# A change to a kernel

A Trainium2 kernel in raw Bass. Each change is traced through the code before it is run; then its result is given, and at the end why.

## The inputs

The reference program's inputs, by name, type and shape:

~~~text
x: float32 [32, 96, 32, 32]
L0_conv_ln1_w: float32 [96]
L0_conv_ln1_b: float32 [96]
L0_conv_ln2_w: float32 [96]
L0_conv_ln2_b: float32 [96]
L0_conv_in_proj_w: float32 [384, 96]
L0_conv_conv_f_w: float32 [192, 1, 4]
L0_conv_conv_f_b: float32 [192]
L0_conv_xproj_f_w: float32 [38, 192]
L0_conv_dtproj_f_w: float32 [192, 6]
L0_conv_dtproj_f_b: float32 [192]
L0_conv_A_f_log: float32 [192, 16]
L0_conv_D_f: float32 [192]
L0_conv_conv_b_w: float32 [192, 1, 4]
L0_conv_conv_b_b: float32 [192]
L0_conv_xproj_b_w: float32 [38, 192]
L0_conv_dtproj_b_w: float32 [192, 6]
L0_conv_dtproj_b_b: float32 [192]
L0_conv_A_b_log: float32 [192, 16]
L0_conv_D_b: float32 [192]
L0_conv_out_proj_w: float32 [96, 192]
L0_conv_dw1_w: float32 [96, 1, 3, 3, 3]
L0_conv_dw1_b: float32 [96]
L0_conv_pw1_w: float32 [384, 96]
L0_conv_pw1_b: float32 [384]
L0_conv_dw2_w: float32 [384, 1, 3, 3, 3]
L0_conv_dw2_b: float32 [384]
L0_conv_pw2_w: float32 [96, 384]
L0_conv_pw2_b: float32 [96]
L1_conv_W_in: float32 [96, 384]
L1_conv_b_in: float32 [384]
L1_conv_w_dw: float32 [192, 1, 3, 3]
L1_conv_b_dw: float32 [192]
L1_conv_A_log: float32 [768, 16]
L1_conv_Dp: float32 [768]
L1_conv_W_x: float32 [768, 38]
L1_conv_W_delta: float32 [6, 768]
L1_conv_b_delta: float32 [768]
L1_conv_ln_g: float32 [192]
L1_conv_ln_b: float32 [192]
L1_conv_W_out: float32 [192, 96]
L2_attn_w1: float32 [192, 96]
L2_attn_bn1_gamma: float32 [192]
L2_attn_bn1_beta: float32 [192]
L2_attn_bn1_mean: float32 [192]
L2_attn_bn1_var: float32 [192]
L2_attn_r: float32 [192, 192]
L2_attn_i: float32 [192, 192]
L2_attn_rb: float32 [192]
L2_attn_ib: float32 [192]
L2_attn_w2: float32 [96, 192]
L2_attn_bn2_gamma: float32 [96]
L2_attn_bn2_beta: float32 [96]
L2_attn_bn2_mean: float32 [96]
L2_attn_bn2_var: float32 [96]
L2_ffn_W1: float32 [384, 96]
L2_ffn_b1: float32 [384]
L2_ffn_W2: float32 [96, 384]
L2_ffn_b2: float32 [96]
L3_attn_w1: float32 [192, 96]
L3_attn_bn1_gamma: float32 [192]
L3_attn_bn1_beta: float32 [192]
L3_attn_bn1_mean: float32 [192]
L3_attn_bn1_var: float32 [192]
L3_attn_r: float32 [192, 192]
L3_attn_i: float32 [192, 192]
L3_attn_rb: float32 [192]
L3_attn_ib: float32 [192]
L3_attn_w2: float32 [96, 192]
L3_attn_bn2_gamma: float32 [96]
L3_attn_bn2_beta: float32 [96]
L3_attn_bn2_mean: float32 [96]
L3_attn_bn2_var: float32 [96]
L3_ffn_W1: float32 [384, 96]
L3_ffn_b1: float32 [384]
L3_ffn_W2: float32 [96, 384]
L3_ffn_b2: float32 [96]
~~~

## The kernel

This version passes the check below. Parts that the changes do not touch are left out, as marked.

~~~python
from contextlib import ExitStack
import math
import numpy as np
import concourse.bass as bass
from concourse import mybir
F32 = mybir.dt.float32
F16 = mybir.dt.float16
BF16 = mybir.dt.bfloat16
F8 = mybir.dt.float8e5
I32 = mybir.dt.int32
ALU = mybir.AluOpType
ACT = mybir.ActivationFunctionType
AX = mybir.AxisListType
IMAGES, C, HW, SIDE = 32, 96, 1024, 32
HALF = 512
FRAMES = 8
SEQS = IMAGES // FRAMES
DI = 192
# ... lines 19 to 22 left out
HID = 384
PAD = 3
LEAD = 32
HALVES = (slice(0, HALF), slice(HALF, HW))
def nth(k):
    return k + 1 + LEAD
def one(ap, i):
    return ap[bass.ds(i, 1)].rearrange("a p n -> (a p) n")
# ... lines 31 to 53 left out
UNROLL = 4
def turns(eng, turn, before, after, unroll=UNROLL, count=IMAGES):
    for k in range(-before, count + after):
        turn(k, k % unroll)
def there(k, count=IMAGES):
    return not isinstance(k, int) or 0 <= k < count
def last(k):
    return min(k, IMAGES - 1) if isinstance(k, int) else k
# ... lines 62 to 76 left out
def l0_in_proj(nc, x, w, xmp, xns):
    with ExitStack() as stack:
        r = Room(nc, "l0in", stack)
        xin = r.sb("xin", [C, SEQS, HW])
        xc, sq = (r.sb(n, [C, 2, HW]) for n in ("xc", "sq")); xn = r.sb("xn", [C, SEQS, HW])
        out = r.sb("out", [128, 2, 2, HW])
        avg = r.sb("avg", [C, C]); lnw = r.sb("lnw", [C, 1]); lnb = r.sb("lnb", [C, 1])
        eps = r.sb("eps", [C, 1]); wt = r.sb("wt", [C, DI]); zero = r.sb("zero", [C, 2 * PAD])
        pm = r.ps("pm", [C, 2, HW]); pp = r.ps("pp", [128, 2, HW])
        s_w, s_pad = r.dma_sem("w"), r.dma_sem("pad")
        s_in = [r.dma_sem(f"in{s}") for s in range(SEQS)]
        s_out = [[r.dma_sem(f"out{p}{q}") for q in range(2)] for p in range(2)]
        s_xn = [r.dma_sem(f"xn{s}") for s in range(SEQS)]
        mean, cent, sqr, var, lnv, rstd, scl, xnd, proj, evac, evacd, const, passed = r.step_sems(
# ... lines 91 to 231 left out
        s_in = [r.dma_sem(f"in{p}") for p in range(2)]
# ... lines 233 to 237 left out
        const, taps, conv, silu, xd, dtc, btm, btc, dtm, absd, expd, lnd, sumd, dud, dutm, dutc, passed = r.step_sems(
            "const", "taps", "conv", "silu", "xd", "dtc", "btm", "btc", "dtm", "absd", "expd", "lnd", "sumd",
            "dud", "dutm", "dutc", "passed")
# ... lines 241 to 447 left out
def l0_out_proj(nc, x, ysf, ysb, xns, w, xm, n2):
    with ExitStack() as stack:
        r = Room(nc, "l0out", stack)
        yf, yb, z = (r.sb(n, [128, SEQS, 2, HW]) for n in ("yf", "yb", "z"))
        xin, zin = (r.sb(n, [C, SEQS, HW]) for n in ("xin", "zin")); wz = r.sb("wz", [C, DI])
        xo, xc, sq, xn = (r.sb(n, [C, 2, HW]) for n in ("xo", "xc", "sq", "xn"))
        avg = r.sb("avg", [C, C]); lnw = r.sb("lnw", [C, 1]); lnb = r.sb("lnb", [C, 1]); eps = r.sb("eps", [C, 1])
        wo = r.sb("wo", [128, 2, C])
        po = r.ps("po", [C, HW]); pm = r.ps("pm", [C, 2, HW]); pz = r.ps("pz", [128, HW])
        s_w = r.dma_sem("w")
        s_in = [r.dma_sem(f"in{s}") for s in range(SEQS)]
# ... lines 459 to 461 left out
        const, zeroed, wide, silu, ysum, gate, proj, resid, mean, cent, sqr, var, lnv, rstd, scl, xnd, passed = r.step_sems(
# ... lines 463 to 468 left out
        with nc.Block() as block:
# ... lines 470 to 538 left out
            def _(pe):
# ... lines 540 to 551 left out
                def turn(c, s):
# ... lines 553 to 559 left out
                    if there(k):
                        pe.wait_ge(sqr, nth(k))
                        average(s % 2, sq).then_inc(var, 1)
                    if there(k1):
                        pe.wait_ge(resid, nth(k1))
                        pe.wait_ge(lnv, nth(k1 - 2))
# ... lines 566 to 577 left out
            def _(act):
# ... lines 579 to 584 left out
                def turn(c, s):
# ... lines 586 to 592 left out
                    if there(k):
                        p = s % 2
                        act.wait_ge(var, nth(k))
                        act.activation(sq[:, p, :], pm[:, p, :], ACT.Ln, bias=eps[:, 0:1]).then_inc(lnv, 1)
                        act.wait_ge(lnv, nth(k))
                        act.activation(sq[:, p, :], sq[:, p, :], ACT.Exp, scale=-0.5).then_inc(rstd, 1)
# ... lines 599 to 601 left out
                    if there(k1):
                        p = s1 % 2
                        act.wait_ge(cent, nth(k1))
                        act.wait_ge(scl, nth(k1 - 2))
                        act.activation(sq[:, p, :], xc[:, p, :], ACT.Square).then_inc(sqr, 1)
                cycles(act, turn, 3)
def banded_conv(nc, stage, tile_of, frame_of, weights, bias, taps_w, steps, per_step, deep, func):
# ... lines 609 to 645 left out
    with ExitStack() as stack:
        r = Room(nc, stage, stack)
        xin = r.sb("xin", [128, 2, 32, T, SIDE])
# ... lines 649 to 665 left out
        zeroed, cleared, turned, mm, evac, back, first, made, added, tapd, merged, done = r.step_sems(
            "zeroed", "cleared", "turned", "mm", "evac", "back", "first", "made", "added", "tapd", "merged", "done")
# ... lines 668 to 686 left out
        with nc.Block() as block:
# ... lines 688 to 801 left out
            def _(act):
# ... lines 803 to 819 left out
                def evacuate(q):
                    u, n = q // 32, q % 32
                    c = in_order(u, n)
                    act.wait_ge(mm, nth(q | 1))
                    if q % GROUP == GROUP - 2:
                        load_weights(q // GROUP + SLOTS)
                    if n == 0 and u > 1:
                        act.wait_ge(back, nth(T * (u - 1) - 1))
                    if n == 16 and u:
                        act.wait_ge(back, nth(T * u - 1))
                    act.activation(stg[:, (2 * u + n // 16) % 3, n % 16, :, :].rearrange("p t y -> p (t y)"),
                                   pc[:, q // 2 % 4, q % 2, :, :, :].rearrange("p h v y -> p (h v y)"), func,
                                   bias=bt[:, u, c:c + 1]).then_inc(evac, 1)
# ... lines 833 to 850 left out
                def close(i, f):
                    act.wait_ge(merged, nth(i * FRAMES + f))
                    act.activation(sm[:, f % 2, :], sm[:, f % 2, :], func, bias=wt[:, i, 9 + 18 * deep:10 + 18 * deep]).then_inc(done, 1)
# ... lines 854 to 902 left out
            def _(dve):
                def turn_in(q):
                    if q < T * UNITS:
# ... lines 906 to 910 left out
                        dve.transpose(xin[:, u % 2, :, t, :].rearrange("p c y -> p y c"), pixels(of)).then_inc(turned, 1)
# ... lines 912 to 974 left out
def l0_expand(nc, g1, w, hid):
    TILES = HID // 128
    with ExitStack() as stack:
# ... lines 978 to 982 left out
        s_in = [r.dma_sem(f"in{s}") for s in range(2)]
        s_out = [r.dma_sem(f"out{t}") for t in range(TILES)]
        proj, evac = r.step_sems("proj", "evac")
        consts = [(wt[:, :], w["pw1"]), (bt[:, :], w["pw1_b"])]
        with nc.Block() as block:
            @block.sync
            def _(sp):
                load_all(sp, s_w, consts)
                for i in range(IMAGES // 2):
                    for s in range(2):
                        k = i * 2 + s
                        sp.wait_ge(proj, nth(k * TILES - 2 * TILES + TILES - 1))
                        sp.dma_start(g[:, s, :], one(g1, k)).then_inc(s_in[s], 16)
# ... lines 996 to 1009 left out
            def _(act):
                act.wait_ge(s_w, 16 * len(consts))
                for i in range(IMAGES // 2):
                    for s in range(2):
                        for t in range(TILES):
# ... lines 1015 to 1017 left out
                            act.activation(out[:, t, :], pp[:, (s * TILES + t) % 2, :], ACT.Identity,
                                           bias=bt[:, t:t + 1]).then_inc(evac, 1)
                            act.wait_ge(evac, nth(q))
                            act.dma_start(one(hid[:, t], i * 2 + s), out[:, t, :]).then_inc(s_out[t], 16)
                for t in range(TILES):
                    act.wait_ge(s_out[t], 16 * IMAGES)
def l1_in_proj(nc, g2, xm, w, x0, xx, zs):
    TILES = HID // 128
    with ExitStack() as stack:
# ... lines 1027 to 1032 left out
        po = r.ps("po", [C, HW]); pg, pv = (r.ps(n, [C, HALF]) for n in ("pg", "pv"))
        pp = r.ps("pp", [128, 2, HW])
        s_w = r.dma_sem("w")
        s_in = [r.dma_sem(f"in{s}") for s in range(2)]
        s_x = [r.dma_sem(f"x{s}") for s in range(2)]
        s_out = [r.dma_sem(f"out{q}") for q in range(4)]
        const, back, resid, summed, mean, neg, cent, sqd, var, lnv, rstd, xnd, proj, evac, evacd, passed = r.step_sems(
# ... lines 1040 to 1045 left out
        with nc.Block() as block:
            @block.sync
            def _(sp):
                load_all(sp, s_w, consts)
                def turn(k, s):
                    p = s % 2
                    if there(k + 3):
# ... lines 1053 to 1056 left out
                        sp.dma_start(xin[:, o, :], one(xm, k + 3)).then_inc(s_in[o], 16)
                    if there(k + 2):
                        sp.wait_ge(resid, nth(k + 2))
                        sp.sem_inc(passed, 1)
                        sp.dma_start(one(x0, k + 2), xo[:, p, :]).then_inc(s_x[p], 16)
                    if there(k):
                        for n, (done, dst, rows, q) in enumerate((
# ... lines 1064 to 1067 left out
                            sp.dma_start(one(dst, k), out[rows, q, :]).then_inc(s_out[n], 16)
# ... lines 1069 to 1074 left out
            def _(dve):
                dve.memset(eps[:, :], 1e-5).then_inc(const, 1)
                dve.wait_ge(s_w, ready)
                def turn(k, s):
                    p, o = s % 2, (s + 1) % 2
                    if there(k + 1):
# ... lines 1081 to 1085 left out
                        dve.tensor_scalar(xc[:, o, :], xo[:, o, :], stats[:, o, NEG:NEG + 1], None, ALU.add).then_inc(cent, 1)
# ... lines 1087 to 1098 left out
                    if there(k + 1):
                        dve.wait_ge(rstd, nth(k + 1))
                        dve.wait_ge(sqd, nth(k + 1))
                        dve.tensor_scalar(xc[:, o, :], xc[:, o, :], stats[:, o, RSTD:RSTD + 1], None, ALU.mult).then_inc(xnd, 1)
                turns(dve, turn, 2, 0, 2)
            @block.tensor
            def _(pe):
                pe.wait_ge(s_w, ready)
                def turn(k, s):
                    p, o = s % 2, (s + 1) % 2
                    def project(q):
                        pe.wait_ge(xnd, nth(k))
# ... lines 1111 to 1122 left out
                    if there(k + 1):
                        pe.wait_ge(sqd, nth(k + 1))
                        pe.wait_ge(lnv, nth(k))
                        pe.matmul(pv[:, 0:1], grp[:, :], stats[:, o, SS:SS + 1], start=True, stop=True).then_inc(var, 1)
                    if there(k + 2):
                        pe.wait_ge(s_in[p], (k + 2 - p) * 16 + 32)
                        pe.wait_ge(resid, nth(k + 1))
                        for hs in HALVES:
                            for t in range(TILES):
                                mm = pe.matmul(po[:, hs], w2[:, t, :], g[:, p, t, hs], start=(t == 0), stop=(t == TILES - 1))
# ... lines 1133 to 1139 left out
                turns(pe, turn, 2, 0, 2)
            @block.scalar
            def _(act):
                act.wait_ge(s_w, ready)
                act.wait_ge(const, nth(0))
                def gated(k, s, q, rows):
                    act.wait_ge(proj, nth(3 * k + q))
                    act.wait_ge(s_out[q + 1], k * 16)
                    act.activation(out[rows, q, :], pp[rows, (s + q) % 2, :], ACT.Silu, bias=bi[rows, q:q + 1]).then_inc(evac, 1)
                def turn(k, s):
                    p, o = s % 2, (s + 1) % 2
                    if there(k + 1):
                        act.wait_ge(cent, nth(k + 1))
                        act.wait_ge(var, nth(k - 1))
                        act.wait_ge(summed, nth(k + 1))
                        act.activation(sq[:, o, :], xc[:, o, :], ACT.Square, accum_out=stats[:, o, SS:SS + 1]).then_inc(sqd, 1)
                        act.preload_act_table_set("natural_log_exp_and_others")
                        act.wait_ge(var, nth(k + 1))
                        act.wait_ge(xnd, nth(k - 1))
                        act.activation(stats[:, o, LNV:LNV + 1], pv[:, 0:1], ACT.Ln, bias=eps[:, 0:1]).then_inc(lnv, 1)
                        act.wait_ge(lnv, nth(k + 1))
# ... lines 1161 to 1164 left out
                    if there(k + 2):
# ... lines 1166 to 1168 left out
                        act.activation(sq[:, p, :], xo[:, p, :], ACT.Copy, accum_out=stats[:, p, SUM:SUM + 1]).then_inc(summed, 1)
                    if there(k):
                        gated(k, s, 2, slice(0, 128))
                turns(act, turn, 2, 0, 2)
def l1_scan_inputs(nc, u1, w, dls, duts, bts, crows, ident):
# ... lines 1174 to 1177 left out
    with ExitStack() as stack:
# ... lines 1179 to 1190 left out
        s_in = [r.dma_sem(f"in{s}") for s in range(UNROLL)]
# ... lines 1192 to 1195 left out
        const, wsummed, xd, dtc, btm, btc, dtm, plus, absd, expd, lnd, sumd, dud, dutm, dutc, passed = r.step_sems(
            "const", "wsummed", "xd", "dtc", "btm", "btc", "dtm", "plus", "absd", "expd", "lnd", "sumd", "dud", "dutm",
            "dutc", "passed")
# ... lines 1199 to 1206 left out
        with nc.Block() as block:
            @block.sync
            def _(sp):
# ... lines 1210 to 1213 left out
                def turn(k, s):
                    for t in range(T):
                        m, v = back(k, t, 3)
                        if there(m):
                            sp.wait_ge(sumd, nth(T * m + v))
                            sp.sem_inc(passed, 1)
                            sp.dma_start(one(dls[:, v], m), dl[:, v, :]).then_inc(s_dl[v], 16)
                        m, v = back(k, t, 6)
                        if v % HT == HT - 1 and there(m):
# ... lines 1223 to 1225 left out
                            sp.dma_start(one(duts[:, g], m), dut[:, g, :, :].rearrange("p b c -> p (b c)"))\
                              .then_inc(s_du[g], 16)
                        if t == 3 and there(k + 1):
# ... lines 1229 to 1231 left out
                            sp.dma_start(one(crows, k + 1), dts[N:2 * N, p, :]).then_inc(s_c[p], 16)
# ... lines 1233 to 1236 left out
                        if t == 5 and there(k + 1):
# ... lines 1238 to 1240 left out
                            sp.dma_start(one(bts, k + 1), bt[:, p, :]).then_inc(s_bt[p], 16)
                for k in range(2):
                    load(k, k)
                turns(sp, turn, 1, 1)
# ... lines 1245 to 1251 left out
            def _(pool):
# ... lines 1253 to 1257 left out
                turns(pool, turn, 1, 1)
            @block.vector
            def _(dve):
# ... lines 1261 to 1284 left out
                turns(dve, turn, 1, 1)
            @block.tensor
            def _(pe):
# ... lines 1288 to 1290 left out
                def turn(k, s):
                    p = (s + 1) % 2
                    def project():
                        pe.wait_ge(s_in[(s + 1) % UNROLL], (k + 1 - (s + 1) % UNROLL) * (16 // UNROLL) + 16)
                        pe.wait_ge(btc, nth(k))
                        for hs in HALVES:
# ... lines 1297 to 1301 left out
                    def deltas(m, v):
                        pe.wait_ge(dtc, nth(m))
                        pe.wait_ge(absd, nth(T * m + v - 2))
                        for hs in HALVES:
# ... lines 1306 to 1332 left out
                turns(pe, turn, 1, 1)
            @block.scalar
            def _(act):
# ... lines 1336 to 1338 left out
                def turn(k, s):
# ... lines 1340 to 1346 left out
                    for t in range(T):
# ... lines 1348 to 1354 left out
                        if there(k):
# ... lines 1356 to 1360 left out
                            act.activation(ln[:, t % 3, :], ln[:, t % 3, :], ACT.Ln, bias=1.0).then_inc(lnd, 1)
# ... lines 1362 to 1367 left out
                turns(act, turn, 1, 1)
def l1_scans(nc, dls, u1, duts, bts, crows, ys, alog, skip, ident, s_sum):
# ... lines 1370 to 1379 left out
    with ExitStack() as stack:
# ... lines 1381 to 1395 left out
        s_in = [r.dma_sem(f"in{s}") for s in range(2)]
# ... lines 1397 to 1399 left out
        aexp, anegd, skipd, multlo, multhi, diagd, expd, trd, scan, begun, prodb, proda, yb, ya, zeroed, heldb, helda, backb, backa, finb, fina, passed = r.step_sems(
            "aexp", "aneg", "skipd", "multlo", "multhi", "diagd", "expd", "trd", "scan", "begun", "prodb", "proda", "yb", "ya", "zeroed", "heldb", "helda", "backb", "backa", "finb", "fina", "passed")
# ... lines 1402 to 1415 left out
        with nc.Block() as block:
            @block.sync
            def _(sp):
# ... lines 1419 to 1435 left out
                def store(b):
                    for j, rows, fin in ((1, slice(0, DHIGH), finb), (0, slice(0, DLOW), fina)):
                        sp.wait_ge(fin, nth(b))
                        sp.sem_inc(passed, 1)
                        sp.dma_start(one(ys[:, j, rows], b), yo[rows, j * HW:j * HW + HW]).then_inc(s_y[j], 16)
# ... lines 1441 to 1655 left out
def l1_out_proj(nc, x0, ys, zs, w, x1):
    with ExitStack() as stack:
# ... lines 1658 to 1660 left out
        yg, sq = (r.sb(n, [128, 2, 2, HW]) for n in ("yg", "sq"))
        rs = r.sb("rs", [128, 2, HW])
        xin = r.sb("xin", [C, UNROLL, HW]); xo = r.sb("xo", [C, 2, HW])
        avg = r.sb("avg", [128, 128]); lg = r.sb("lg", [128, 2]); lb = r.sb("lb", [128, 2]); eps = r.sb("eps", [128, 1])
        wo = r.sb("wo", [128, 2, C])
        pm, pv = (r.ps(n, [128, HW]) for n in ("pm", "pv")); po = r.ps("po", [C, HW])
        s_w = r.dma_sem("w")
        s_y, s_z, s_xin = ([r.dma_sem(f"{n}{v}") for v in range(UNROLL)] for n in ("y", "z", "xin"))
        s_x = [r.dma_sem(f"x{p}") for p in range(2)]
        const, zeroed, mean, cent, sqr, var, lnv, rstd, scl, gate, proj, resid, passed = r.step_sems(
            "const", "zeroed", "mean", "cent", "sqr", "var", "lnv", "rstd", "scl", "gate", "proj", "resid", "passed")
        consts = [(avg[:, :], w["avg192"]), (lg[:, :], w["ln_g"]), (lb[:, :], w["ln_b"]), (wo[:, 0, :], w["wo"][0:DLOW, :]),
# ... lines 1673 to 1675 left out
        with nc.Block() as block:
            @block.sync
            def _(sp):
                load_all(sp, s_w, consts)
                def load_y(k, v):
                    sp.dma_start(y[:, v, 0, :], one(ys[:, 0], k)).then_inc(s_y[v], 16)
                    sp.dma_start(y[0:DHIGH, v, 1, :], one(ys[:, 1, 0:DHIGH], k)).then_inc(s_y[v], 16)
                def load_z(k, v):
                    sp.dma_start(z[:, v, 0, :], one(zs[:, 0:DLOW, :], k)).then_inc(s_z[v], 16)
                    sp.dma_start(z[0:DHIGH, v, 1, :], one(zs[:, DLOW:DI, :], k)).then_inc(s_z[v], 16)
                def load_x(k, v):
                    sp.dma_start(xin[:, v, :], one(x0, k)).then_inc(s_xin[v], 16)
                def turn(k, s):
                    if there(k + 4):
                        sp.wait_ge(cent, nth(2 * k + 1))
# ... lines 1691 to 1700 left out
                    if there(k - 2):
                        sp.wait_ge(resid, nth(k - 2))
                        sp.sem_inc(passed, 1)
                        sp.dma_start(one(x1, k - 2), xo[:, s % 2, :]).then_inc(s_x[s % 2], 16)
# ... lines 1705 to 1710 left out
                turns(sp, turn, 0, 2)
# ... lines 1712 to 1714 left out
            def _(dve):
                dve.memset(y[DHIGH:128, :, 1, :], 0.0).then_inc(zeroed, 1)
                dve.memset(sq[DHIGH:128, :, 1, :], 0.0).then_inc(zeroed, 1)
                dve.memset(yg[DHIGH:128, :, 1, :], 0.0).then_inc(zeroed, 1)
                dve.memset(wo[DHIGH:128, 1, :], 0.0).then_inc(zeroed, 1)
                dve.memset(eps[:, :], 1e-5).then_inc(const, 1)
                dve.wait_ge(s_w, ready)
                def turn(k, s):
                    p = s % 2
                    if there(k - 2):
# ... lines 1725 to 1728 left out
                        dve.tensor_tensor(xo[:, p, :], xin[:, v, :], po[:, :], ALU.add).then_inc(resid, 1)
# ... lines 1730 to 1741 left out
                    if there(k + 2):
                        v = (s + 2) % UNROLL
                        dve.wait_ge(mean, nth(k + 2))
                        dve.wait_ge(sqr, nth(2 * (k - 2) + 1))
                        dve.wait_ge(scl, nth(2 * (k - 2) + 1))
                        for q, rows in parts:
                            dve.tensor_tensor(yc[rows, v, q, :], y[rows, v, q, :], pm[rows, :], ALU.subtract).then_inc(cent, 1)
                turns(dve, turn, 2, 2)
            @block.tensor
            def _(pe):
                pe.wait_ge(s_w, ready)
                pe.wait_ge(zeroed, nth(3))
                def product(target, weights, source):
                    for hs in HALVES:
# ... lines 1756 to 1758 left out
                def turn(k, s):
                    if there(k + 2):
                        v = (s + 2) % UNROLL
                        pe.wait_ge(s_y[v], (k + 2 - v) * 8 + 32)
                        pe.wait_ge(cent, nth(2 * (k + 1) + 1))
                        product(pm, lambda q: avg[:, :], lambda q, hs: y[:, v, q, hs]).then_inc(mean, 1)
                    if there(k + 1):
                        p = (s + 1) % 2
                        pe.wait_ge(sqr, nth(2 * (k + 1) + 1))
                        pe.wait_ge(lnv, nth(k))
                        product(pv, lambda q: avg[:, :], lambda q, hs: sq[:, p, q, hs]).then_inc(var, 1)
                    if there(k - 1):
# ... lines 1771 to 1773 left out
                        product(po, lambda q: wo[:, q, :], lambda q, hs: yg[:, o, q, hs]).then_inc(proj, 1)
                turns(pe, turn, 2, 2)
            @block.scalar
            def _(act):
                act.preload_act_table_set("natural_log_exp_and_others")
                act.wait_ge(const, nth(0))
                def turn(k, s):
                    if there(k + 2):
                        p, v = s % 2, (s + 2) % UNROLL
                        act.wait_ge(var, nth(k))
                        for q, rows in parts:
                            act.wait_ge(cent, nth(2 * (k + 2) + q))
                            act.activation(sq[rows, p, q, :], yc[rows, v, q, :], ACT.Square).then_inc(sqr, 1)
                    if there(k + 1):
                        o = (s + 1) % 2
                        act.wait_ge(var, nth(k + 1))
                        act.wait_ge(scl, nth(2 * (k - 1) + 1))
                        act.activation(rs[:, o, :], pv[:, :], ACT.Ln, bias=eps[:, 0:1]).then_inc(lnv, 1)
                        act.wait_ge(lnv, nth(k + 1))
                        act.activation(rs[:, o, :], rs[:, o, :], ACT.Exp, scale=-0.5).then_inc(rstd, 1)
                turns(act, turn, 2, 2)
def attention(nc, stage, t_in, w, t_out):
    H2 = 96
    QUARTER = HALF // 2
    TT = HALF // 128
    with ExitStack() as stack:
        r = Room(nc, stage, stack)
        xin = r.sb("xin", [C, UNROLL, HW])
        xc, sq, xo, xr = (r.sb(n, [C, 2, HW]) for n in ("xc", "sq", "xo", "xr"))
# ... lines 1803 to 1815 left out
        avg = r.sb("avg", [C, C]); eps = r.sb("eps", [C, 1])
# ... lines 1817 to 1820 left out
        pm = r.ps("pm", [C, HW]); ph = r.ps("ph", [128, 2, HALF]); px = r.ps("px", [H2, 2, TT, 2, 128])
        s_w = r.dma_sem("w")
        s_in = [r.dma_sem(f"in{s}") for s in range(UNROLL)]
        s_x = [r.dma_sem(f"x{s}") for s in range(2)]
        s_xr = [r.dma_sem(f"xr{s}") for s in range(2)]
        (const, setup, mean, cent, sqr, var, lnv, rstd, xnd, hmm, hev, diff, quad, spin, dft, reads, fold, fixed, gmm, gev, inv,
         bnd, even, odd, whole, resid, passed) = r.step_sems(
            "const", "setup", "mean", "cent", "sqr", "var", "lnv", "rstd", "xnd", "hmm", "hev", "diff", "quad", "spin", "dft",
            "reads", "fold", "fixed", "gmm", "gev", "inv", "bnd", "even", "odd", "whole", "resid", "passed")
        consts = [(avg[:, :], w["avg"]), (w1[:, :], w["w1"]), (w2[:, :, :], w["w2"]), (pick[:, :, :], w["pick"]),
# ... lines 1831 to 1838 left out
        with nc.Block() as block:
            @block.sync
            def _(sp):
                load_all(sp, s_w, consts)
                def load(k, s):
                    sp.dma_start(xin[:, s % UNROLL, :], one(t_in, k)).then_inc(s_in[s % UNROLL], 16)
                def turn(k, s):
                    if there(k + 4):
                        sp.wait_ge(cent, nth(k))
# ... lines 1848 to 1850 left out
                    if there(k - 3):
                        sp.wait_ge(resid, nth(k - 3))
                        sp.sem_inc(passed, 1)
                        sp.dma_start(one(t_out, k - 3), xo[:, p, :]).then_inc(s_x[p], 16)
                    if there(k - 1):
                        sp.dma_start(xr[:, p, :], one(t_in, k - 1)).then_inc(s_xr[p], 16)
# ... lines 1857 to 1860 left out
                turns(sp, turn, 0, 3)
# ... lines 1862 to 1864 left out
            def _(act):
                act.wait_ge(const, nth(1))
                act.wait_ge(s_w, ready)
                act.activation(row[:, 0, :], bn1[:, VAR, :], ACT.Ln, bias=eps[0:1, 0:1]).then_inc(setup, 1)
                act.activation(col[:, 0:1], bn2[:, VAR:VAR + 1], ACT.Ln, bias=eps[:, 0:1]).then_inc(setup, 1)
# ... lines 1870 to 1879 left out
                def turn(k, s):
                    for g in range(2):
                        relu(k + 1, s + 1, g)
                    if there(k - 3):
                        act.wait_ge(inv, nth(k - 3))
                        act.wait_ge(resid, nth(k - 4))
                        act.activation(yv[:, 0:QUARTER], pm[:, 0:QUARTER], ACT.Identity, scale=col[:, 2:3],
                                       bias=col[:, 3:4]).then_inc(bnd, 1)
                        act.activation(yv[:, QUARTER:HW], pm[:, QUARTER:HW], ACT.Identity, scale=col[:, 2:3]).then_inc(bnd, 1)
                    for g in range(2, TT):
                        relu(k + 1, s + 1, g)
                    if there(k + 2):
                        act.wait_ge(cent, nth(k + 2))
                        act.wait_ge(xnd, nth(k))
                        act.activation(sq[:, s % 2, :], xc[:, s % 2, :], ACT.Square).then_inc(sqr, 1)
# ... lines 1895 to 1900 left out
                    if there(k + 2):
                        act.wait_ge(var, nth(k + 2))
                        act.activation(sq[:, s % 2, :], pm[:, :], ACT.Ln, bias=eps[:, 0:1]).then_inc(lnv, 1)
                        act.wait_ge(lnv, nth(k + 2))
                        act.activation(sq[:, s % 2, :], sq[:, s % 2, :], ACT.Exp, scale=-0.5).then_inc(rstd, 1)
                    if there(k):
                        for c in range(2):
                            act.wait_ge(dft, nth(4 * k + 2 + c))
                            act.wait_ge(fixed, nth(3 * (k - 1) + 2))
                            for dst, part, coef, bias in ((fa, 0, 0, 2), (fb, 0, 1, 3), (fq, 1, 1, None), (fr, 1, 0, None)):
                                act.activation(dst[:, c, :].rearrange("p (g f) -> p g f", g=TT), px[:, c, :, part, :],
                                               ACT.Identity, scale=cplx[:, coef, c:c + 1],
                                               bias=0.0 if bias is None else cplx[:, bias, c:c + 1]).then_inc(reads, 1)
                turns(act, turn, 2, 3)
            @block.tensor
            def _(pe):
# ... lines 1917 to 1933 left out
                def turn(k, s):
                    if there(k + 1):
                        pe.wait_ge(xnd, nth(k + 1))
# ... lines 1937 to 1944 left out
                    if there(k + 2):
# ... lines 1946 to 1948 left out
                        pe.wait_ge(lnv, nth(k + 1))
                        for hs in HALVES:
                            mm = pe.matmul(pm[:, hs], avg[:, :], xin[:, v, hs], start=True, stop=True)
# ... lines 1952 to 1955 left out
                    if there(k - 2):
                        for half, source in enumerate((xs, xd)):
                            pe.wait_ge(fixed, nth(3 * (k - 2) + 2))
                            pe.wait_ge(hev, nth(TT * last(k + 1) + TT - 1))
# ... lines 1960 to 1965 left out
                    if there(k + 2):
                        pe.wait_ge(sqr, nth(k + 2))
                        for hs in HALVES:
                            mm = pe.matmul(pm[:, hs], avg[:, :], sq[:, s % 2, hs], start=True, stop=True)
                        mm.then_inc(var, 1)
                    if there(k):
                        transform(k, s, 1)
                    if there(k - 2):
                        pe.wait_ge(gev, nth(2 * (k - 2) + 1))
                        pe.wait_ge(bnd, nth(2 * (k - 3) + 1))
                        pe.wait_ge(lnv, nth(last(k + 2)))
                        for e, table in ((2, io[:, 0]), (3, io[:, 1]), (0, ie[:, 0]), (1, ie[:, 1])):
                            for a in range(2):
                                mm = pe.matmul(pm[:, e * QUARTER:(e + 1) * QUARTER], gt[:, a, e, :], table[:, a, :],
                                               start=(a == 0), stop=(a == 1))
                        mm.then_inc(inv, 1)
                turns(pe, turn, 2, 3)
            @block.vector
            def _(dve):
                dve.memset(eps[:, :], 1e-5).then_inc(const, 1)
# ... lines 1986 to 2000 left out
                def turn(k, s):
# ... lines 2002 to 2010 left out
                    if there(k + 2):
                        dve.wait_ge(mean, nth(k + 3))
                        dve.wait_ge(xnd, nth(k))
                        dve.tensor_tensor(xc[:, s % 2, :], xin[:, (s + 2) % UNROLL, :], pm[:, :], ALU.subtract).then_inc(cent, 1)
# ... lines 2015 to 2047 left out
                    if there(k + 2):
                        dve.wait_ge(rstd, nth(k + 2))
                        dve.wait_ge(hmm, nth(TT * k + TT - 1))
                        dve.tensor_tensor(xn[0:C, s % 2, :], xc[:, s % 2, :], sq[:, s % 2, :], ALU.mult).then_inc(xnd, 1)
                    if there(k - 3):
# ... lines 2053 to 2068 left out
                        for half, sign in enumerate((1.0, -1.0)):
                            for b, scale in ((0, sign), (1, sign * ROOT)):
                                dve.scalar_tensor_tensor(out=blocks(xo[:, p, HALVES[half]])[:, :, b, :],
                                                         in0=blocks(ov)[:, :, b, :], scalar=scale, in1=blocks(ev)[:, :, b, :],
                                                         op0=ALU.mult, op1=ALU.add).then_inc(whole, 1)
                        dve.wait_ge(s_xr[p], (m - p) * 8 + 16)
                        dve.wait_ge(whole, nth(4 * m + 3))
                        dve.tensor_tensor(xo[:, p, :], xo[:, p, :], xr[:, p, :], ALU.add).then_inc(resid, 1)
                turns(dve, turn, 2, 3)
def quant_ffn(nc, stage, t_in, w, t_out):
    TILES = HID // 128
    with ExitStack() as stack:
        r = Room(nc, stage, stack)
        xin = r.sb("xin", [C, UNROLL, HW])
        xc, sq, xo = (r.sb(n, [C, 2, HW]) for n in ("xc", "sq", "xo"))
        xr = r.sb("xr", [C, 2, HW])
        x8 = r.sb("x8", [C, 2, HW], F8)
        y16, z16 = (r.sb(n, [128, 2, TILES, HW], F16) for n in ("y16", "z16"))
        h8 = r.sb("h8", [128, 2, TILES, HW], F8)
        o16, p16 = (r.sb(n, [C, 2, HW], F16) for n in ("o16", "p16"))
        avg = r.sb("avg", [C, C]); eps = r.sb("eps", [C, 1])
        w1 = r.sb("w1", [C, HID]); w2 = r.sb("w2", [128, TILES, C]); b1 = r.sb("b1", [128, TILES]); b2 = r.sb("b2", [C, 1])
        w18 = r.sb("w18", [C, HID], F8); w28 = r.sb("w28", [128, TILES, C], F8)
        b18 = r.sb("b18", [128, TILES], F8); b28 = r.sb("b28", [C, 1], F8)
        pm = r.ps("pm", [C, HW]); po = r.ps("po", [C, HW]); ph = r.ps("ph", [128, 2, HW])
        s_w = r.dma_sem("w")
        s_in = [r.dma_sem(f"in{s}") for s in range(UNROLL)]
        s_x = [r.dma_sem(f"x{s}") for s in range(2)]
        s_r = [r.dma_sem(f"r{s}") for s in range(2)]
        (const, mean, cent, sqr, var, lnv, rstd, xnd, mm1, ev1, bias1, cast, castd, mm2, ev2, bias2, resid, passed) = r.step_sems(
            "const", "mean", "cent", "sqr", "var", "lnv", "rstd", "xnd", "mm1", "ev1", "bias1", "cast", "castd", "mm2",
            "ev2", "bias2", "resid", "passed")
        consts = [(avg[:, :], w["avg"]), (w1[:, :], w["W1"]), (w2[:, :, :], w["W2"]), (b1[:, :], w["b1"]), (b2[:, :], w["b2"])]
        ready = 16 * len(consts)
        ON_POOL = 2
        with nc.Block() as block:
            @block.sync
# ... lines 2106 to 2116 stand in the diff
                        sp.dma_start(xr[:, s % 2, :], one(t_in, k)).then_inc(s_r[s % 2], 16)
                    if there(k - 1):
                        p = (s - 1) % 2
# ... lines 2120 to 2126 stand in the diff
            def _(pool):
                def turn(k, s):
                    if there(k):
                        for t in range(ON_POOL):
                            pool.wait_ge(bias1, nth(TILES * k + t))
                            pool.wait_ge(mm2, nth(k - 2))
                            pool.sem_inc(passed, 1)
                            pool.tensor_copy(h8[:, s % 2, t, :], z16[:, s % 2, t, :], saturate=False).then_inc(cast, 1)
                turns(pool, turn, 2, 1)
            @block.vector
            def _(dve):
                dve.memset(eps[:, :], 1e-5).then_inc(const, 1)
                dve.wait_ge(s_w, ready)
                for a, b in ((w18[:, :], w1[:, :]), (w28[:, :, :], w2[:, :, :]), (b18[:, :], b1[:, :]), (b28[:, :], b2[:, :])):
                    dve.tensor_copy(a, b, saturate=False).then_inc(const, 1)
                dve.wait_ge(const, nth(4))
                dve.tensor_copy(b1[:, :], b18[:, :]).then_inc(const, 1)
# ... lines 2144 to 2161 stand in the diff
                        dve.wait_ge(mm1, nth(TILES * (k - 1) + TILES - 1))
# ... lines 2163 to 2174 stand in the diff
                        dve.tensor_scalar(p16[:, p, :], o16[:, p, :], b2[:, 0:1], None, ALU.add).then_inc(bias2, 1)
                        dve.wait_ge(bias2, nth(k - 1))
# ... lines 2177 to 2182 stand in the diff
                pe.wait_ge(s_w, ready)
                pe.wait_ge(const, nth(6))
                def turn(k, s):
                    def hidden(t):
                        pe.wait_ge(xnd, nth(k))
                        pe.wait_ge(ev1, nth(TILES * k + t - 2))
                        pe.sem_inc(passed, 1)
                        for hs in HALVES:
# ... lines 2191 to 2223 stand in the diff
                def turn(k, s):
                    def evacuate(t):
                        act.wait_ge(mm1, nth(TILES * k + t))
                        act.wait_ge(bias1, nth(TILES * (k - 2) + t))
                        act.activation(y16[:, s % 2, t, :], ph[:, (s * TILES + t) % 2, :], ACT.Copy).then_inc(ev1, 1)
# ... lines 2229 to 2235 stand in the diff
                        evacuate(0)
                    if there(k + 2):
# ... lines 2238 to 2250 stand in the diff
    BLOCKS = HW // 128
    ROUNDS = 2 * N
    STEPS = ROUNDS * T
    COLUMNS = (0, 256, 128)
    SPLIT = (range(0, 3), range(3, 5), range(5, 7))
    LAST = BLOCKS - 1
    LOADS = 3 * 16
    SPREAD = 4 * 16
    AHEAD = 2
    LO, HI = HALVES
    with ExitStack() as stack:
        r = Room(nc, stage, stack)
        dl = r.sb("dl", [128, 2, T, HW]); u = r.sb("u", [128, T, HW])
        dut = r.sb("dut", [128, 2, BLOCKS, T * 128])
        bt = r.sb("bt", [128, 2, 2, BLOCKS, N])
        cc = r.sb("cc", [128, 4, T, HW])
        dm = r.sb("dm", [128, 2, BLOCKS, T * 128])
        da = r.sb("da", [128, 4, HW]); h = r.sb("h", [128, 6, HW])
        pr = r.sb("pr", [128, 4, HW]); yo = r.sb("yo", [128, T, HW])
        st = r.sb("st", [128, 2, N, T])
        a = r.sb("a", [128, T, N]); dd = r.sb("dd", [128, T])
        idt = r.sb("id", [128, 128])
        pd = r.ps("pd", [128, 2, HALF]); py = r.ps("py", [128, T, HW])
        s_w = r.dma_sem("w")
        s_in = [r.dma_sem(f"in{s}") for s in range(2)]
        s_cc = [r.dma_sem(f"cc{s}") for s in range(4)]
        s_u, s_y = r.dma_sem("u"), r.dma_sem("y")
        aexp, anegd, cleared, multlo, multhi, multlast, expd, trlo, trhi, scanlo, scanhi, kept, prod, ysum, fin, passed = r.step_sems(
            "aexp", "aneg", "cleared", "multlo", "multhi", "multlast", "expd", "trlo", "trhi", "scanlo", "scanhi", "kept", "prod", "ysum",
            "fin", "passed")
        consts = [(a[:, :, :], alog), (dd[:, :], skip), (idt[:, :], ident)]
        ready = 16 * len(consts)
        def loaded(eng, c, p):
            eng.wait_ge(s_in[p], c * LOADS + LOADS)
# ... lines 2285 to 2291 left out
        with nc.Block() as block:
# ... lines 2293 to 2365 left out
            def _(pe):
# ... lines 2367 to 2382 left out
                def add_y(c, s, half):
# ... lines 2384 to 2388 left out
                    mm = pe.matmul(py[:, j, HALVES[half]], idt[:, :], pr[:, s % 4, HALVES[half]],
# ... lines 2390 to 2493 left out
def build(nc, x, w, out, s_sum):
# ... lines 2495 to 2549 left out
    for layer in (2, 3):
        own = {n[:-2]: ap for n, ap in w.items() if n.endswith(f"_{layer}")} | {n: w[n] for n in ("avg", "fe", "fo", "ie", "io", "pick")}
        mixed = dram(f"mixed{layer}", (IMAGES, C, HW))
        attention(nc, f"att{layer}", now, own, mixed)
        after = out if layer == 3 else dram("t2", (IMAGES, C, HW))
        quant_ffn(nc, f"ffn{layer}", mixed, own, after)
        now = after
def shape_constants():
# ... lines 2558 to 2568 left out
    tables = {"pick": pick, "ident": np.eye(128, dtype=f),
              "avg": np.full((C, C), 1 / C, f),
# ... lines 2571 to 2579 left out
def arranged(v):
# ... lines 2581 to 2606 left out
    def volume_tables(taps, offsets, per_step):
# ... lines 2608 to 2622 left out
        last = cat([blocks[:, per_step], parts[:, per_step, :, None]], 2)
        bias = parts[:, :per_step].reshape(1, steps * per_step, 32)
        return {"band": band.reshape(pairs, 128, 2, 3, 128), "edge": np.stack([rows[2], rows[0]], 1),
                "bias": np.broadcast_to(bias, (128, steps * per_step, 32)),
                "taps": last[:, None].repeat(4, axis=1).reshape(steps, 128, 28).swapaxes(0, 1)}
# ... lines 2628 to 2657 left out
    for layer in (2, 3):
# ... lines 2659 to 2670 left out
        w[f"b1_{layer}"], w[f"b2_{layer}"] = tiles(v[b + "b1"], 3), column(v[b + "b2"])
# ... lines 2672 to 2688 left out
~~~

## The check

Each version is built for the chip and then run in the instruction-level simulator with its race detector on. The run must end, and the outputs must be finite and agree with the reference within bounds. A version can fail by a data race, a semaphore race, a deadlock, NaN or inf, wrong values, a read of memory that it has not written, or a refusal by the build. The simulator fills memory that was never written with NaN and refuses most reads of bytes that still belong to an earlier tile.

## Change 1, to the kernel above

~~~diff
--- before.py
+++ after.py
@@ -2106,11 +2106,10 @@
             def _(sp):
                 load_all(sp, s_w, consts)
                 def turn(k, s):
-                    if there(k + 3):
-                        o = (s + 3) % UNROLL
-                        sp.wait_ge(cent, nth(k - 1))
+                    if there(k + 4):
+                        sp.wait_ge(cent, nth(k))
                         sp.sem_inc(passed, 1)
-                        sp.dma_start(xin[:, o, :], one(t_in, k + 3)).then_inc(s_in[o], 16)
+                        sp.dma_start(xin[:, s % UNROLL, :], one(t_in, k + 4)).then_inc(s_in[s % UNROLL], 16)
                     if there(k):
                         sp.wait_ge(resid, nth(k - 2))
                         sp.sem_inc(passed, 1)
@@ -2120,7 +2119,7 @@
                         sp.wait_ge(resid, nth(k - 1))
                         sp.sem_inc(passed, 1)
                         sp.dma_start(one(t_out, k - 1), xo[:, p, :]).then_inc(s_x[p], 16)
-                turns(sp, turn, 3, 1)
+                turns(sp, turn, 4, 1)
                 for s in range(2):
                     sp.wait_ge(s_x[s], 16 * IMAGES // 2)
             @block.gpsimd
@@ -2144,18 +2143,25 @@
                 dve.tensor_copy(b2[:, :], b28[:, :]).then_inc(const, 1)
                 dve.wait_ge(const, nth(6))
                 def turn(k, s):
-                    def add_bias(t):
+                    def add_bias(k, p, t):
                         dve.wait_ge(ev1, nth(TILES * k + t))
-                        dve.wait_ge(cast, nth(ON_POOL * (k - 2) + min(t, ON_POOL - 1)))
-                        dve.wait_ge(castd, nth(k - 2))
-                        dve.tensor_scalar(z16[:, s % 2, t, :], y16[:, s % 2, t, :], b1[:, t:t + 1], 0.0, ALU.add, ALU.max)\
+                        if t < ON_POOL:
+                            dve.wait_ge(cast, nth(ON_POOL * (k - 2) + t))
+                        else:
+                            dve.wait_ge(castd, nth(k - 2))
+                        dve.tensor_scalar(z16[:, p, t, :], y16[:, p, t, :], b1[:, t:t + 1], 0.0, ALU.add, ALU.max)\
                            .then_inc(bias1, 1)
                     if there(k + 2):
                         p = s % 2
                         dve.wait_ge(mean, nth(k + 2))
                         dve.tensor_tensor(xc[:, p, :], xin[:, (s + 2) % UNROLL, :], pm[:, :], ALU.subtract).then_inc(cent, 1)
-                    if there(k):
-                        add_bias(0)
+                    if there(k - 1):
+                        p = (s - 1) % 2
+                        add_bias(k - 1, p, 2)
+                        dve.wait_ge(bias1, nth(TILES * (k - 1) + 2))
+                        dve.wait_ge(mm2, nth(k - 3))
+                        dve.sem_inc(passed, 1)
+                        dve.tensor_copy(h8[:, p, 2, :], z16[:, p, 2, :], saturate=False).then_inc(castd, 1)
                     if there(k + 1):
                         p = (s + 1) % 2
                         dve.wait_ge(rstd, nth(k + 1))
@@ -2163,12 +2169,7 @@
                         dve.sem_inc(passed, 1)
                         dve.tensor_tensor(x8[:, p, :], xc[:, p, :], sq[:, p, :], ALU.mult, saturate=False).then_inc(xnd, 1)
                     if there(k):
-                        add_bias(1)
-                        add_bias(2)
-                        dve.wait_ge(bias1, nth(TILES * k + 2))
-                        dve.wait_ge(mm2, nth(k - 2))
-                        dve.sem_inc(passed, 1)
-                        dve.tensor_copy(h8[:, s % 2, 2, :], z16[:, s % 2, 2, :], saturate=False).then_inc(castd, 1)
+                        add_bias(k, s % 2, 0)
                     if there(k - 1):
                         p = (s - 1) % 2
                         dve.wait_ge(ev2, nth(k - 1))
@@ -2177,6 +2178,8 @@
                         dve.wait_ge(s_x[p], (k - 1 - p) * 8)
                         dve.wait_ge(s_r[p], (k - 1 - p) * 8 + 16)
                         dve.tensor_tensor(xo[:, p, :], xr[:, p, :], p16[:, p, :], ALU.add).then_inc(resid, 1)
+                    if there(k):
+                        add_bias(k, s % 2, 1)
                 turns(dve, turn, 2, 1)
             @block.tensor
             def _(pe):
@@ -2191,33 +2194,35 @@
                             mm = pe.matmul(ph[:, (s * TILES + t) % 2, hs], w18[:, t * 128:(t + 1) * 128], x8[:, s % 2, hs],
                                            start=True, stop=True)
                         mm.then_inc(mm1, 1)
-                    if there(k + 1):
-                        pe.wait_ge(sqr, nth(k + 1))
-                        pe.wait_ge(cent, nth(k + 1))
-                        for hs in HALVES:
-                            mm = pe.matmul(pm[:, hs], avg[:, :], sq[:, (s + 1) % 2, hs], start=True, stop=True)
-                        mm.then_inc(var, 1)
                     if there(k):
                         hidden(0)
                         hidden(1)
-                    if there(k + 2):
-                        pe.wait_ge(s_in[(s + 2) % UNROLL], (k + 2 - (s + 2) % UNROLL) * (16 // UNROLL) + 16)
-                        pe.wait_ge(lnv, nth(k + 1))
+                    if there(k + 3):
+                        v = (s + 3) % UNROLL
+                        pe.wait_ge(s_in[v], (k + 3 - v) * (16 // UNROLL) + 16)
+                        pe.wait_ge(cent, nth(k + 2))
                         for hs in HALVES:
-                            mm = pe.matmul(pm[:, hs], avg[:, :], xin[:, (s + 2) % UNROLL, hs], start=True, stop=True)
+                            mm = pe.matmul(pm[:, hs], avg[:, :], xin[:, v, hs], start=True, stop=True)
                         mm.then_inc(mean, 1)
-                    if there(k):
-                        hidden(2)
                     if there(k - 1):
                         pe.wait_ge(cast, nth(ON_POOL * (k - 1) + ON_POOL - 1))
                         pe.wait_ge(castd, nth(k - 1))
-                        pe.wait_ge(ev2, nth(k - 2))
+                        pe.wait_ge(lnv, nth(last(k + 1)))
                         pe.sem_inc(passed, 1)
                         for hs in HALVES:
                             for t in range(TILES):
                                 mm = pe.matmul(po[:, hs], w28[:, t, :], h8[:, (s - 1) % 2, t, hs], start=(t == 0), stop=(t == TILES - 1))
                         mm.then_inc(mm2, 1)
-                turns(pe, turn, 2, 1)
+                    if there(k):
+                        hidden(2)
+                    if there(k + 2):
+                        pe.wait_ge(sqr, nth(k + 2))
+                        pe.wait_ge(ev2, nth(k - 1))
+                        pe.wait_ge(lnv, nth(k + 1))
+                        for hs in HALVES:
+                            mm = pe.matmul(po[:, hs], avg[:, :], sq[:, s % 2, hs], start=True, stop=True)
+                        mm.then_inc(var, 1)
+                turns(pe, turn, 3, 1)
             @block.scalar
             def _(act):
                 act.wait_ge(const, nth(0))
@@ -2229,7 +2234,7 @@
                     if there(k + 1):
                         p = (s + 1) % 2
                         act.wait_ge(var, nth(k + 1))
-                        act.activation(sq[:, p, :], pm[:, :], ACT.Ln, bias=eps[:, 0:1]).then_inc(lnv, 1)
+                        act.activation(sq[:, p, :], po[:, :], ACT.Ln, bias=eps[:, 0:1]).then_inc(lnv, 1)
                         act.wait_ge(lnv, nth(k + 1))
                         act.activation(sq[:, p, :], sq[:, p, :], ACT.Exp, scale=-0.5).then_inc(rstd, 1)
                     if there(k):
@@ -2238,13 +2243,13 @@
                         act.wait_ge(cent, nth(k + 2))
                         act.wait_ge(xnd, nth(k))
                         act.activation(sq[:, s % 2, :], xc[:, s % 2, :], ACT.Square).then_inc(sqr, 1)
-                    if there(k):
-                        evacuate(1)
-                        evacuate(2)
                     if there(k - 1):
                         act.wait_ge(mm2, nth(k - 1))
                         act.wait_ge(bias2, nth(k - 3))
                         act.activation(o16[:, (s - 1) % 2, :], po[:, :], ACT.Copy).then_inc(ev2, 1)
+                    if there(k):
+                        evacuate(1)
+                        evacuate(2)
                 turns(act, turn, 2, 1)
 def l0_scans(nc, stage, dls, us, duts, bts, crows, ys, alog, skip, ident):
     T = 3
~~~

### Trace

1. The diff, in order.
- SP: xin load moves from image k+3 (waits `cent` k-1) to k+4 (waits `cent` k), slot s%4; the range starts at -4.
- DVE: `add_bias` takes k and p, and splits its `cast`/`castd` wait by t. Tile 2 and its h8 copy move to the next turn, before xnd. Tiles 0 and 1 move after xnd and after resid.
- PE: `mean` runs one image earlier (k+3) and waits `cent` k+2. `var` moves from pm to po, at k+2. `mm2` drops its `ev2` wait and gains `lnv`. `hidden(2)` moves after `mm2`. The range starts at -3.
- ACT: Ln reads po; `ev2` moves before `evacuate(1)`.

2. SP loads. At k=-4, s=0, image 0 goes to slot 0 behind `cent` nth(-4)=29, below LEAD. At k=0 image 4 goes to slot 0 behind `cent` 0. Could PE still read slot 0? `cent` 0 waited for `mean` 0, which is that read, so both readers are finished. At k=27 image 31 goes to slot 3. PE at k=-3 has v=0 and waits 16; for image 4 it waits 4*4+16=32. Both counts match, and each slot has one load in flight.

3. pm. Its only writer is now `mean` and its only reader is `cent`. `mean` k+3 waits `cent` k+2, so the read of image k+2 ends before the overwrite. At k=-3 the wait is nth(-1)=32, the lead.

4. po, now with two users. PE order in turn k is `mm2` k-1, then `var` k+2. `var` k+2 waits `ev2` k-1 (the reader of `mm2` k-1) and `lnv` k+1 (the previous Ln). `mm2` k-1 waits `lnv` last(k+1), the reader of the `var` k+1 written in turn k-1. For k=0: `var` 2 waits `ev2` nth(-1) and `lnv` 1. Both are sound.

5. Does the tail lose `ev2`? Turn 30 issues `mm2` 29 and no `var`, because image 32 does not exist. Turn 31 issues `mm2` 30 with `lnv` 31, which no longer implies `ev2` 29. It also waits `castd` 30, issued in DVE turn 31. DVE turn 30 already passed `dve.wait_ge(ev2, nth(k - 1))` for 29. So `castd` 30 carries `ev2` 29; likewise `castd` 31 carries `ev2` 30. The removed wait is replaced by that chain, and no bank is shared by a write and a read at once.

6. bias1 order. DVE turn 0 issues (0,0),(0,1); turn 1 issues (0,2),(1,0),(1,1); turn 32 issues (31,2). The counts run 0,1,2,3,... as nth(3k+t) requires. For z16, tiles 0 and 1 wait the pool copy two images back by 2(k-2)+t, and tile 2 waits `castd` k-2. The h8 copy of k-1 waits its own `bias1` and `mm2` k-3, the last reader of that half.

7. x8, ph, y16, o16. xnd k+1 waits `mm1` of 3(k-1)+2, so all three hidden products of k-1 have read x8. `hidden` t waits `ev1` 3k+t-2, the last reader of its ph half. y16 waits `bias1` 3(k-2)+t, and o16 waits `bias2` k-3. Moving the calls keeps these counts.

8. sq. Square k+2 waits xnd k, the last reader of that half. `var` k+2 reads after `sqr` k+2, and Ln k+2 waits `var` k+2. Exp waits `lnv`. Ordered.

9. xc. `cent` k+2 overwrites xc[k%2], read by Square k and xnd k. Square precedes `rstd` k on ACT, for which xnd waited. Is xnd itself ordered? In the old code `mean` k+2 came after `hidden(0)` of k, which waits xnd k. Now `mean` k+2 is in PE turn k-1, after only xnd k-1, so that chain is gone. What remains is DVE's own queue: xnd 0 in turn -1 directly precedes `cent` 2 in turn 0. This is a read followed by a write on one engine, not a read of fresh data.

10. The Trainium skill's VectorE page calls that engine strict FIFO, and says an unheld next operation can start earlier than the drain; its stale results are for reads after writes. In order, xnd reads each element before the following operation can write it, both streaming the same [C, HW] layout. From turn 2 on, turn k-1 also waits on `bias2`, raised by an instruction queued after xnd. p16 is a like case: its write for k-1 is separated from the read in resid k-3 by queue order and later completions. The open point is whether the detector accepts xnd 0 and `cent` 2, and xnd 1 and `cent` 3, by queue order alone. The printed lines do not settle that.

11. Deadlock, turn k.
- PE `hidden(0)`, `hidden(1)`: need xnd k and `ev1` up to 3k-1, all from turn k-1.
- `mean` k+3: needs `cent` k+2, the first DVE operation of turn k, which needs `mean` k+2 from PE turn k-1. Its load is in SP turn k-1, behind resid k-3 at most.
- `mm2` k-1: needs pool casts fed by DVE turn k-1, `castd` k-1 fed by ACT's `evacuate(2)` of turn k-1, and `lnv` k+1, first on ACT.
- ACT `evacuate(0)`: needs `hidden(0)`. Square needs `cent` k+2. `ev2` k-1 needs `mm2` k-1, which needs nothing later on ACT. `evacuate(2)` needs `hidden(2)`, which needs `ev1` 3k.
- DVE xnd k+1: needs `rstd` k+1, from `var` k+1 at the end of PE turn k-1. `add_bias` 0 needs `evacuate(0)`, resid needs `ev2`, and `add_bias` 1 needs `evacuate(1)`, in ACT's own order.
Every edge points back or earlier in the same turn.

12. Ends. PE turn -2 makes `var` 0 from ACT's Square 0 of turn -2, fed by `cent` 0 of DVE turn -2 and `mean` 0 of PE turn -3. At turn 32, `mm2` 31, `ev2` 31, resid 31 and store 31 all have an issuer. Nothing is left waiting.

13. Legality. po is [C, HW] f32 like pm, so each half is one bank. The `var` operands keep their dtype and shapes. No tile is added.

14. Forecast: values, counts and the wait graph hold. The riskiest new access is `var` in po, closed by `pe.wait_ge(ev2, nth(k - 1))` and `pe.wait_ge(lnv, nth(last(k + 1)))`. The remaining doubt is the xc overwrite at the first turns, ordered only by the vector queue; if it were refused, a data race would be the failure. A pass is the likelier outcome.

Verdict before the run: it passes the check (chance of passing: 62 in 100).

### Result

The version failed with a data race.

~~~text
RaceCondition: Single-core race (core 0)
WRITE(ffn2_xc) without proper synchronization with prior op READ(ffn2_xc) which is DVE instruction #10354, but this WRITE is only synchronized with DVE instructions through #10353.
Prior Instruction I-198321 : DVE TensorTensor out=[dt.float8e5@ffn2_x8_set:[[2048, 96], [1, 1024]]] in=[dt.float32@ffn2_xc_set:[[2048, 96], [1, 1024]], dt.float32@ffn2_sq_set:[[2048, 96], [1, 1024]]] op=AluOpType.mult  update:S[ffn2_xnd]++1
Current Instruction I-198323 : DVE TensorTensor wait:S[ffn2_mean]>=35 out=[dt.float32@ffn2_xc_set:[[2048, 96], [1, 1024]]] in=[dt.float32@ffn2_xin_set+2048:[[4096, 96], [1, 1024]], dt.float32@ffn2_pm_set:[[1024, 96], [1, 1024]]] op=AluOpType.subtract  update:S[ffn2_cent]++1
~~~

## Trying a fix

Steps 9 and 10 left this open. `S[ffn2_mean]>=35` is nth(2), so I-198323 is `cent` 2; I-198321 is xnd 0, DVE #10354, with the ordering reaching only #10353. `cent` 3 after xnd 1 is equally bare. A wait on `xnd` nth(k) before `cent` covers both.

~~~diff
--- before.py
+++ after.py
@@ -2155,4 +2155,5 @@
                         p = s % 2
                         dve.wait_ge(mean, nth(k + 2))
+                        dve.wait_ge(xnd, nth(k))
                         dve.tensor_tensor(xc[:, p, :], xin[:, (s + 2) % UNROLL, :], pm[:, :], ALU.subtract).then_inc(cent, 1)
                     if there(k - 1):
~~~

The wait makes xnd k complete before `cent` k+2 overwrites its half of xc. xnd k is issued in DVE turn k-1, and turns -2 and -1 ask only for 31 and 32, within the lead, so no cycle arises. Later xnd increments come after the wait. p16 is covered by the next turn's `bias1` wait, and po by steps 4 and 5. A fault hidden behind this one remains the main risk. Chance of passing: 88 in 100.

The patched version passed the check.

The pass confirms that the missing completion of xnd before the reuse of `xc` was this fault, and that nothing else stopped the check; the patched version was not run on a chip. The wait cures it for both early pairs, though `cent` 3 after xnd 1 had no run of its own. It gives up the freedom to start the subtract on queue order alone; from turn 2 on, completions waited for earlier already gave that order. The change stays whole.

## Why change 1 failed

The rule comes from the message: between two DVE instructions like these, a write is accepted only behind reads whose completion has reached it, and order on DVE's own queue is not such a completion. Before the change, `pe.wait_ge(xnd, nth(k))` in `hidden(0)` stood ahead of the mean product that the subtract waits for.

On a chip harm is unclear and seems unlikely, with both operations streaming the same layout in order (not run).

The trace in hindsight. Step 9 found the very pair and the lost chain: "What remains is DVE's own queue". Step 10 then let strict FIFO and in-order streaming argue for a pass while leaving the detector's view open, and step 14 named `var` in po as the riskiest access. Step 10 also credits the strict FIFO statement to the VectorE page, which does not make it; it stands on the PSUM and TensorE pages.

The printed kernel spoke against the forecast: DVE waits on its own semaphores, as in `dve.wait_ge(bias1, nth(TILES * (k - 1) + 2))`, and attention's matching subtract carries `dve.wait_ge(xnd, nth(k))`. The first guards a read of fresh data and does not prove the rule for a write after a read, but attention's line guards exactly this reuse of `xc`.

Steps 4, 5 and 11, on po and on deadlock, recount correctly, and the pass of the patched version agrees with them.

To carry over. When a producer on another engine is moved an image earlier, list what its semaphore used to imply about the waiting engine's own earlier reads. Under this checker, when VectorE overwrites a buffer half that it has read, the completion of that read must reach the write, by a wait (on VectorE's own semaphore or through a chain over another engine) or an explicit drain, since queue order does not count.
